# A change to a kernel

A Trainium2 kernel in raw Bass. Each change is traced through the code before it is run; then its result is given, and at the end why.

## The inputs

The reference program's inputs, by name, type and shape:

~~~text
x: float32 [3125, 256]
src: int32 [103125]
dst: int32 [103125]
edge_attr_20: float32 [103125, 20]
edge_weight: float32 [103125]
edge_weight_n2: float32 [103125]
L0_gnn_W: float32 [4, 256, 64]
L0_gnn_att_src: float32 [4, 64]
L0_gnn_att_dst: float32 [4, 64]
L0_gnn_bias: float32 [256]
L1_gnn_Wf1: float32 [20, 256]
L1_gnn_bf1: float32 [256]
L1_gnn_Wf2: float32 [256, 256]
L1_gnn_bf2: float32 [256]
L1_gnn_Wu1: float32 [256, 256]
L1_gnn_bu1: float32 [256]
L1_gnn_Wu2: float32 [256, 256]
L1_gnn_bu2: float32 [256]
L1_gnn_gamma: float32 [256]
L1_gnn_beta: float32 [256]
L2_gnn_gamma: float32 [256]
L2_gnn_beta: float32 [256]
L2_gnn_W_in: float32 [256, 256]
L2_gnn_b_in: float32 [256]
L2_gnn_W_out: float32 [256, 256]
L2_gnn_b_out: float32 [256]
L2_gnn_W_x2i: float32 [512, 512]
L2_gnn_b_x2i: float32 [512]
L2_gnn_W_h2h: float32 [256, 512]
L3_gnn_W_g1: float32 [256, 32]
L3_gnn_as_g1: float32 [32]
L3_gnn_ad_g1: float32 [32]
L3_gnn_b_g1: float32 [32]
L3_gnn_W_g2: float32 [32, 32]
L3_gnn_as_g2: float32 [32]
L3_gnn_ad_g2: float32 [32]
L3_gnn_b_g2: float32 [32]
L3_gnn_W_gf: float32 [32, 32]
L3_gnn_b_gf: float32 [32]
L3_gnn_W_m1: float32 [256, 64]
L3_gnn_b_m1: float32 [64]
L3_gnn_g_m1: float32 [64]
L3_gnn_be_m1: float32 [64]
L3_gnn_W_m2: float32 [64, 64]
L3_gnn_b_m2: float32 [64]
L3_gnn_g_m2: float32 [64]
L3_gnn_be_m2: float32 [64]
L3_gnn_W_m3: float32 [64, 32]
L3_gnn_b_m3: float32 [32]
L3_gnn_g_m3: float32 [32]
L3_gnn_be_m3: float32 [32]
L3_gnn_W_f: float32 [32, 256]
L3_gnn_b_f: float32 [256]
~~~

## The kernel

This version passes the check below. Parts that the changes do not touch are left out, as marked.

~~~python
from contextlib import ExitStack
import concourse.bass as bass
from concourse import mybir
F32 = mybir.dt.float32
BF16 = mybir.dt.bfloat16
F16 = mybir.dt.float16
I32 = mybir.dt.int32
ALU = mybir.AluOpType
ACT = mybir.ActivationFunctionType
AX = mybir.AxisListType.X
N = 3125
E = 103125
D = 256
P = 125
NT = N // P
LANES = 128
EC = 806
TAIL = E - (LANES - 1) * EC
EP, NQ = 816, 204
# ... lines 20 to 26 left out
assert EC - TAIL <= LANES
NB = NT * NT
CT_G = 12
# ... lines 30 to 34 left out
HEADS, FH = 4, 64
G3 = 32
HID, LAT = 64, 32
NSL = 5
NNI = NT // NSL
EPS = 1e-5
BIG = 1e30
SLOPE = 0.2
ROUND = 12582912.0
C_S, C_D, C_W, C_OW, C_REC = 0, 1, 2, 3, 4
QP = 12
S_IDX, S_LO, S_W, S_REC = D, D + 1, D + 2, D + 4
A_PART = (0, 0, 0, 1, 1, 2)
W_PART = (0, 1, 2, 0, 1, 0)
RK = len(A_PART) * (RB + 1)
NW = 5
# ... lines 51 to 57 stand in the diff
GE_C = TG * SLOTS
S2_G = -(-EC // TG)
S2_EARLY = 16 * SLOTS
assert S2_EARLY <= 4 * NT + 7 - SLOTS
S2_LATE = S2_G - 24 * SLOTS
def skewed(eng, turns, slots, stages, tail=0):
    deepest = max(lag for _, lag in stages)
    assert deepest < slots
# ... lines 66 to 87 left out
def gnn_kernel(nc, x, src, dst, edge_attr_20, edge_weight, edge_weight_n2, w, out):
    ctx = ExitStack()
    with ctx:
# ... lines 91 to 105 left out
        d_as = dram("src_scores", (HEADS * NT, P))
# ... lines 107 to 117 left out
        arena = sb("arena", [LANES, AR])
        def view(off, rows, n):
            assert off + n <= AR, (off, n)
            return arena[0:rows, off:off + n]
# ... lines 122 to 144 left out
        o_rec = o_e + 12 * EP
        pos_c = col(3).bitcast(I32).rearrange("p (j q) -> p j q", q=4)
        rec_c = view(o_rec, LANES, EC * C_REC).rearrange("p (e c) -> p e c", c=C_REC)
# ... lines 148 to 150 left out
        assert 1000 + NQ * 8 <= o_e - o_sd
        h1 = view(0, LANES, NT * HEADS * (FH + 1)).rearrange("p (i h f) -> p i h f", h=HEADS, f=FH + 1)
        o_b = NT * HEADS * (FH + 1)
        xs0 = view(o_b, P, NT * D).rearrange("p (i f) -> p i f", f=D)
        o_aux = o_b + NT * D
# ... lines 156 to 174 left out
        wf1 = view(o_wt + 3 * D + 4 * G3, RB + 1, 2 * D).rearrange("p (n f) -> p n f", n=2)
        assert o_wt + 5 * D + 4 * G3 <= o_e + 6 * EP, (o_wt, o_e)
        assert o_wt + 5 * D + 4 * G3 <= o_e + 3 * EP
# ... lines 178 to 188 stand in the diff
        o_tab = o_wt + 5 * D + 4 * G3
        assert o_stage + 3 * PAIRS * P <= o_tab
        tables = view(o_tab, 1, TAB).bitcast(I32)
# ... lines 192 to 200 left out
        assert o_diag <= o_e + 3 * EP
        tjunk = view(o_e + 4 * EP, LANES, NB)
        o_ohw = o_diag + HALF
        ohw = view(o_ohw, LANES, 4 * CT_G * P).rearrange("p (r j a k) -> p r j a k", r=2, j=CT_G, a=2)
# ... lines 205 to 215 stand in the diff
        o_x = o_c + AB
        xs = view(o_x, P, NT * D).rearrange("p (i f) -> p i f", f=D)
# ... lines 218 to 220 left out
        assert o_t + 9 * WD <= o_rec, (o_t + 9 * WD, o_rec)
# ... lines 222 to 224 left out
        r0T = view(0, LANES, 2 * N).rearrange("p (c n) -> p c n", c=2)
        r1T = view(o_r1, LANES, 2 * N).rearrange("p (c n) -> p c n", c=2)
# ... lines 227 to 236 left out
        assert T1 * C_REC + NB <= NT * D
        tables_w = view(o_oh + 2 * F_T * P, 1, TAB).bitcast(I32)
        assert o_oh + 2 * F_T * P + TAB <= o_x
# ... lines 240 to 275 left out
        oring = view(0, P, NSL * D).rearrange("p (s f) -> p s f", s=NSL)
# ... lines 277 to 280 left out
        idn = sb("idn", [LANES, LANES])
        idnb = sb("idnb", [LANES, LANES], BF16)
# ... lines 283 to 288 left out
        neg1, big1 = sb("neg1", [LANES, 1]), sb("big1", [LANES, 1])
# ... lines 290 to 306 left out
        mx = sb("mx", [P, NT, HEADS])
        amx = sb("amx", [P, NT, HEADS])
# ... lines 309 to 321 left out
        TOT = 60
# ... lines 323 to 334 left out
        assert o_w[0] <= 8 * D
# ... lines 336 to 340 left out
        bias0, bias_io, bg = sb("bias0", [P, D]), sb("bias_io", [P, 2 * D]), sb("bg", [P, 2, G3])
        cols = sb("cols", [LANES, 16])
# ... lines 343 to 348 stand in the diff
            return ps[2 + sl % 3]
        def third_at(sl):
# ... lines 351 to 357 left out
        W_RUN = (512 - LANES) // CT_G
        run_w = ps[7][:, LANES:512]
        IN_RUN = 512 // CT_G
        def weights_at(n):
            return 512 * (4 + n // IN_RUN) + CT_G * (n % IN_RUN)
        s = {n: sem(n) for n in """zeroed r_dve r_pe cleared consts in_edges in_ew in_x filled blank_c blank_s w_small w_more w_next  ln_stats link   go pool_go
             cnt_ready prefix_ready sorted_s att_ready parts_in
             r_built r_turn r_tcp r_cnt r_same r_relu r_red      r_end
             q_rec q_part q_sp q_dk q_mm q_mul q_red q_pos  ends_out ends_in tab_made tab_out tab_in
# ... lines 367 to 373 stand in the diff
             wb_oh wb_mm wb_free wb_ev
             table_ready a_mm a_cp""".split()}
        st_c = [sem(f"st_c{n}") for n in range(5)]
        st_w = [sem(f"st_w{n}") for n in range(3)]
        ctl = [sem(f"ct_ld{n}") for n in range(4)]
# ... lines 379 to 386 left out
        def nsem(name):
            if name[1:].isdigit():
                assert int(name[1:]) in NODE[name[0]], name
                return node[name[0]]
            if name not in slot_sem:
                slot_sem[name] = sem(name)
            return slot_sem[name]
        def nbase(name):
            return sum(NT * NODE_RATE.get(f"{name[0]}{k}", 1) for k in NODE[name[0]] if k < int(name[1:]))
        def nwait(eng, name, it, sl, back=0, c=0):
# ... lines 397 to 401 left out
            eng.wait_ge(nsem(name), nbase(name) + r * NSL * it + r * (sl - back) + (c or r))
        def all_tiles(eng, name):
            eng.wait_ge(nsem(name), nbase(name) + NT * NODE_RATE.get(name, 1))
# ... lines 405 to 410 left out
        def tiles(eng, *stages):
            skewed(eng, NNI, NSL, stages)
        def rows_of(i):
            return bass.ds(P * i, P)
        def flat(ap):
            return ap.rearrange("p a f -> p (a f)")
        def tile_no(it, sl):
            return NSL * it + sl
        def by_node(ap):
            return ap.rearrange("(i p) f -> p i f", p=P)
        def turn_wait(eng, semaphore, rate, slots, it, sl, back=0, c=0, base_=0):
# ... lines 422 to 426 left out
        Q_CUT = (0, 4, 24, 60, 96, 132, 168, NQ)
        Q_BATCH = len(Q_CUT) - 1
        FILTERS = EP // GE_C
        GROUPS = NB // PAIRS
        def by_pool(g):
            return g < S2_EARLY or g >= S2_LATE
        def ring_done(sl):
            return 16 * sum(by_pool(k) + min(TG, EC - TG * k) for k in range(sl, S2_G, SLOTS))
# ... lines 435 to 441 stand in the diff
        CT_USE = dict(maxima=(NT, 2), gat0=(NW * NT, 3), sums=(4 * NT, 3), gat1=(NW * NT, 4), gat2=(NW * NT, 4))
        def wait_counts(eng, stage_, q):
# ... lines 444 to 449 left out
            eng.wait_ge(ctl[r], 16 * (earlier + q // CT_USE[stage_][1] + 1))
# ... lines 451 to 462 left out
        def wload(to, frm):
            W_LOADS.append((to, frm))
        def wmore(to, frm):
            W_MORE.append((to, frm))
        def wlate(to, frm):
            W_LATE.append((to, frm))
# ... lines 469 to 509 left out
        def _(sp):
            def by_lane(to, frm, semaphore):
# ... lines 512 to 514 left out
                sp.dma_start(to[127:128, 0:TAIL], frm[(LANES - 1) * EC:E].unsqueeze(0)).then_inc(semaphore, 16)
# ... lines 516 to 523 left out
            for to, frm in W_LOADS:
                sp.dma_start(to, frm).then_inc(s["w_small"], 16)
# ... lines 526 to 534 left out
            for to, frm in W_MORE:
                sp.dma_start(to, frm).then_inc(s["w_more"], 16)
# ... lines 537 to 540 left out
            sp.dma_start(d_as, rows_t[:, 0, :]).then_inc(s["as_out"], 16)
            sp.wait_ge(s["cleared"], 3)
            sp.wait_ge(s["ends_in"], 16)
            sp.dma_start(ends_b, d_ends.rearrange("s d -> (s d)").partition_broadcast(LANES)).then_inc(s["ends_in"], 16)
# ... lines 545 to 570 left out
            for to, frm in W_LATE:
                sp.dma_start(to, frm).then_inc(s["w_next"], 16)
            sp.wait_ge(s["tab_out"], 32)
            sp.dma_start(tables, d_tab).then_inc(s["tab_in"], 16)
            sp.wait_ge(s["as_out"], 16)
            sp.wait_ge(s["scattered_c"], 16 * EC)
            for n in range(12):
# ... lines 578 to 584 stand in the diff
                sp.dma_start(ring_s[:, g % SLOTS, :, :], vf[:, TG * g:TG * (g + 1), :]).then_inc(fst[g % SLOTS], 16)
            def terms_out(n, rows):
                sp.wait_ge(s["ab_copied"], sum(1 if g["H"] == 1 else 2 for g in GAT[:n + 1]))
# ... lines 588 to 593 left out
            def terms_in(n, wn):
# ... lines 595 to 598 left out
                sp.dma_start(g["ab"][wn % 2], v.partition_broadcast(LANES)).then_inc(ab_in[wn % 2], 16)
            def attention_loads(n):
                g = GAT[n]
                for q in range(NW * NT):
# ... lines 603 to 610 left out
                    sp.dma_start(g["ct"][:, r, :], v_ct[:, b, WD * wn:WD * (wn + 1)]).then_inc(ctl[r], 16)
                    if n == 0 and wn == NW - 1 and b == 4:
                        sp.wait_ge(s["g_pre"], (NW - 1) * NT * HEADS)
                        for a, b_ in lanes_of(P):
# ... lines 615 to 621 stand in the diff
                sp.wait_ge(ringed[sl], ring_done(sl))
            all_tiles(sp, "a1")
            for a, b in lanes_of(P):
# ... lines 625 to 636 left out
            for n in range(12):
                cut = slice(n * (T1 // 12), (n + 1) * (T1 // 12))
                sp.dma_start(pay_w.rearrange("p c t -> p t c")[:, cut, :], vc[:, cut, :]).then_inc(s["cb_pay"], 16)
# ... lines 640 to 644 left out
            for r in range(3):
                sp.wait_ge(st_w[r], 16 * len(range(r, GROUPS, 3)))
# ... lines 647 to 653 left out
            for q in range(4 * NT):
# ... lines 655 to 659 left out
                sp.dma_start(a_ring[q % 3][:, 0:n], (v_in, v_out)[way][:, b, a0:a0 + n]).then_inc(ctl[q % 3], 16)
            for n in (1, 2):
                sp.wait_ge(s["as_copied"], n + 1)
                sp.dma_start(d_as[0:NT, :], rows_t[0:NT, 0, :]).then_inc(s["as_out"], 16)
                sp.wait_ge(s["as_out"], 16 * (n + 1))
                sp.dma_start(as3, d_as[0:NT, :].rearrange("i p -> (i p)").partition_broadcast(LANES))\
                  .then_inc(s["as_in"], 16)
# ... lines 667 to 670 left out
                        sp.dma_start(mask3[a:b, i % 4, :], masks[P * i + a:P * i + b, :]).then_inc(mask_in[i % 4], 16)
                terms_out(n, 2 * NT)
                attention_loads(n)
# ... lines 674 to 683 stand in the diff
            done = [0]
            def settle(ins):
                done[0] += 1
# ... lines 687 to 693 left out
            G.memset(idn[:, :], 0.0)
# ... lines 695 to 699 left out
            settle(G.affine_select(out=idn[:, :], in_=idn[:, :], compare_op=ALU.not_equal, fill=1.0,
# ... lines 701 to 771 left out
        def _(act):
            A = nc.scalar.activation
# ... lines 774 to 776 left out
            def turn_copies(g):
                act.wait_ge(s["r_turn"], 2 * g + 1)
                A(flat(sqt[:, 4 * g:4 * g + 4, :]), ps[0], ACT.Copy).then_inc(s["r_tcp"], 1)
# ... lines 780 to 782 left out
                A(flat(dqt[:, g % 3, :, :]), ps[1], ACT.Copy).then_inc(s["r_tcp"], 1)
                act.wait_ge(s["r_cnt"], g + 1)
                A(flat(bt[:, 1 + 4 * g:5 + 4 * g, :]), ps[2 + g % 2][:, 0:4 * NT], ACT.Copy).then_inc(s["r_tcp"], 1)
            def shared(g):
                for z in range(4 * g, 4 * g + 4):
# ... lines 788 to 790 left out
                    A(flat(same[:, z % 3, :, :]), ps[4 + z % 4], ACT.Relu, bias=neg1[:, :]).then_inc(s["r_relu"], 1)
# ... lines 792 to 796 left out
            for n in range(NQ // QP):
# ... lines 798 to 800 left out
                for q in range(4):
                    quarter = slice(32 * q, 32 * (q + 1))
                    A(spread[quarter, n % 2, :, q, :], parts[quarter, n % 2, :, :, :].rearrange("p j k d -> p j (k d)"),
                      ACT.Copy).then_inc(s["q_sp"], 1)
            def normalised(it, sl, to, rows=None):
                i = tile_no(it, sl)
                return A(to, flat((xs if rows is None else rows)[:, bass.ds(i, 1), :]), ACT.Relu,
                         bias=lnb[:, bass.ds(i, 1)], scale=lrstd[:, bass.ds(i, 1)])
            def to_ring(name, freed_by, rows=None):
                def stage_(it, sl):
                    nwait(act, freed_by, it, sl, back=NSL)
                    normalised(it, sl, hs[:, sl, :], rows).then_inc(nsem(name), 1)
                return stage_
            def norm_ready(name, ap):
                wait_once(act, "variance", name)
                A(ap, ap, ACT.Sqrt).then_inc(once["deviation"], 1)
                wait_once(act, "norm", name)
            def table0(it, sl):
# ... lines 819 to 822 left out
                A(flat(asd[0:P, i, :]), ps[3 + sl][0:P, D:TABW], ACT.Copy).then_inc(nsem("o0"), 1)
# ... lines 824 to 827 left out
            A(rows_t[:, 0, :], ps[0][0:HEADS * NT, 0:P], ACT.Copy).then_inc(s["as_copied"], 1)
            act.wait_ge(s["cleared"], 3)
            def attr_copy(it, sl):
                turn_wait(act, s["f_turned"], 1, SLOTS, it, sl)
                turn_wait(act, s["f_hidden"], 1, SLOTS, it, sl, back=2)
                A(rT[:, sl % 2, :], ps[4][0:RK, :], ACT.Copy).then_inc(s["f_tcopied"], 1)
            def silu(it, sl):
# ... lines 835 to 837 left out
                A(hidT[:, sl % 2, 1, :], ps[6], ACT.Silu).then_inc(s["f_act"], 1)
# ... lines 839 to 855 left out
            def begin_counts(m):
                two = [n for n in (2 * m, 2 * m + 1) if n < NB and n % (NT + 1) == 0]
                if not two:
                    A(ps[m % 4], zero1[:, :].to_broadcast([LANES, 512]), ACT.Copy).then_inc(s["cb_free"], 2)
                    return
                for n in (2 * m, 2 * m + 1):
                    frm = diag if n in two else zero1[:, :].to_broadcast([LANES, HALF])
                    last = A(ps[m % 4][:, HALF * (n % 2):HALF * (n % 2 + 1)], frm, ACT.Copy)
                last.then_inc(s["cb_free"], 2)
            def begin_weights(m):
                A(ps[m % 4], zero1[:, :].to_broadcast([LANES, 512]), ACT.Copy).then_inc(s["wb_free"], 2)
            def store_counts(g):
                blk, d0 = divmod(PAIRS * g, NT)
                cut, to = slice(PAIRS * (g % 3), PAIRS * (g % 3 + 1)), slice(P * d0, P * (d0 + PAIRS))
                for v, frm in ((v_ct, stage_c), (v_in, stage_in)):
                    act.dma_start(v[:, blk, to], frm[:, cut, :].rearrange("p b k -> p (b k)")).then_inc(st_c[g % 3], 16)
# ... lines 872 to 875 left out
            def sums_out(ends_, mm, taken, stored_on, each, begin, store, parts):
# ... lines 877 to 879 left out
                for m in range(twos):
# ... lines 881 to 884 left out
                    for n in range(a, z):
                        if n % PAIRS == 0 and n // PAIRS >= 3:
                            act.wait_ge(stored_on[n // PAIRS % 3], 16 * each * (n // PAIRS // 3))
# ... lines 888 to 890 left out
                    for u, v, b in [(a_, z_, 0)] if a_ < z_ else [(a_, a_ + 1, 0), (0, z_, 1)]:
                        for to, c, width in parts:
                            last = A(to[:, u:v, :], sums[:, b:b + v - u, c:c + width], ACT.Copy)
# ... lines 894 to 902 left out
                while stored < GROUPS:
                    store(stored)
                    stored += 1
# ... lines 906 to 932 stand in the diff
                act.wait_ge(s["as_out"], 16 * (n + 1))
                for k in range(2 if n == 0 else 1):
                    rows = HEADS * NT if n == 0 else 2 * NT
                    act.wait_ge(s["ab_turned"], n + 1)
                    A(rows_t[0:rows, k, :], ps[k][0:rows, 0:P], ACT.Copy).then_inc(s["ab_copied"], 1)
            def attention(n):
                g = GAT[n]
                H, F = g["H"], g["F"]
                mm0, out0 = g_steps[n], 2 * NW * sum(x_["H"] for x_ in GAT[:n])
                def scores(q):
                    wn, rest = divmod(q, NT * H)
                    b, h_ = divmod(rest, H)
                    act.wait_ge(s["g_pre"], mm0 + q + 1)
                    one = asd[:, b, h_:h_ + 1] if n == 0 else h3[:, b, G3 + 1:G3 + 2]
                    A(g["e1"][:, q % g["RE"], :], g["e1"][:, q % g["RE"], :], ACT.Exp, bias=one).then_inc(s["g_exp"], 1)
                def sums_out(q):
                    wn, rest = divmod(q, NT * H)
                    b, h_ = divmod(rest, H)
# ... lines 951 to 953 left out
                    for c, (a, z) in enumerate(WCUT):
                        to = g["outT"][0:F + 1, h_, :] if n == 0 else g["outT"][0:F + 1, :]
                        A(to[:, WD * wn + a:WD * wn + z], ps[gat_bank(n, wn, h_, c)][0:F + 1, 0:z - a], ACT.Copy)\
# ... lines 957 to 964 left out
            def h1_(it, sl):
                normalised(it, sl, flat(r1[:, bass.ds(tile_no(it, sl), 1), :])).then_inc(nsem("a1"), 1)
# ... lines 967 to 973 left out
            def agg(it, sl):
                nwait(act, "t2", it, sl, back=NSL)
                A(hs[:, sl, :], flat(r0[:, bass.ds(tile_no(it, sl), 1), :]), ACT.Copy).then_inc(nsem("a2"), 1)
            def silu_u(it, sl):
# ... lines 978 to 980 left out
                A(gu[:, sl, 1, :], second_at(sl)[:, P:2 * P], ACT.Silu, bias=cols[:, 1:2]).then_inc(nsem("b2"), 1)
            def bias_u(it, sl):
                nwait(act, "q2", it, sl)
                for c in range(2):
                    last = A(r1T[:, c, rows_of(tile_no(it, sl))], third_at(sl)[:, c * P:(c + 1) * P], ACT.Identity,
                             bias=cols[:, 2 + c:3 + c])
                last.then_inc(nsem("y2"), 1)
            act.wait_ge(s["e_add"], NG)
            tiles(act, (agg, 0), (silu_u, 2), (bias_u, 3))
            def affine(name, source, freed_by):
                def stage_(it, sl):
                    for f in freed_by:
                        nwait(act, f, it, sl, back=NSL)
                    for c in range(2):
                        last = A(tT[:, sl, c, :], source[:, c, rows_of(tile_no(it, sl))], ACT.Identity,
                                 bias=bsh[:, c:c + 1], scale=bsc[:, c:c + 1])
                    last.then_inc(nsem(name), 1)
# ... lines 998 to 1012 left out
            def gates(it, sl):
                nwait(act, "x4", it, sl)
                nwait(act, "d4", it, sl, back=1)
                for c in range(4):
                    last = A(gT[:, c, :], ps[3 + sl][:, c * P:(c + 1) * P], ACT.Sigmoid if c < 2 else ACT.Tanh,
                             bias=cols[:, 12 + c:13 + c])
                last.then_inc(nsem("g4"), 1)
            tiles(act, (gates, 0))
            def bias_stage(name, got, to, frm, bias):
                def stage_(it, sl):
                    nwait(act, got, it, sl)
                    A(to[:, rows_of(tile_no(it, sl))], frm(sl), ACT.Identity, bias=bias).then_inc(nsem(name), 1)
                return stage_
            def scores_copy(n):
                act.wait_ge(s["as_turned"], n + 1)
                act.wait_ge(s["ab_out"], (0, 32, 48)[n])
                A(rows_t[0:NT, 0, :], ps[0][0:NT, 0:P], ACT.Copy).then_inc(s["as_copied"], 1)
            def norm_relu(n, to, rows):
                norm_ready(f"bn{n}", bsc[0:rows, 0:1])
                A(to, to, ACT.Relu, bias=bsh[0:rows, 0:1], scale=bsc[0:rows, 0:1]).then_inc(once["relu"], 1)
# ... lines 1033 to 1041 left out
            def relu_out(name, freed_by):
                def stage_(it, sl):
                    nwait(act, freed_by, it, sl, back=NSL)
                    A(hs[:, sl, 0:G3], flat(acc3[:, bass.ds(tile_no(it, sl), 1), 0:G3]), ACT.Relu)\
                        .then_inc(nsem(name), 1)
# ... lines 1047 to 1055 left out
            def gf_bias(it, sl):
                nwait(act, "m9", it, sl)
                nwait(act, "f9", it, sl, back=NSL)
                A(tT[0:LAT, sl, 1, :], ps[3 + sl][0:LAT, 256:256 + P], ACT.Identity, bias=cols3[0:LAT, 9:10])\
                    .then_inc(nsem("b9"), 1)
            def out_relu(it, sl):
                nwait(act, "o9", it, sl)
                nwait(act, "y9", it, sl, back=NSL)
                A(hs[:, sl, :], ps[3 + sl][0:P, 0:D], ACT.Relu).then_inc(nsem("w9"), 1)
# ... lines 1065 to 1067 left out
        def _(pe):
# ... lines 1069 to 1123 left out
            for k in range(NQ // 2):
                n, j0 = divmod(2 * k, QP)
# ... lines 1126 to 1133 left out
            def turn(name, got, freed_by, rows=2 * LANES, banks=3):
                def stage_(it, sl):
# ... lines 1136 to 1143 left out
                    last.then_inc(nsem(name), 1)
                return stage_
            def table(name, got, freed_by, wide_w, width):
                def stage_(it, sl):
# ... lines 1148 to 1152 left out
                    last.then_inc(nsem(name), 1)
# ... lines 1154 to 1158 left out
            def scores_turn(n):
                pe.wait_ge(s["as_made"], n + 1)
                rows = HEADS * NT if n == 0 else NT
                frm = abc[:, 0:HEADS if n == 0 else 1, :].rearrange("p h i -> p (h i)")
                nc.tensor.transpose(ps[0][0:rows, 0:P], frm, idn[0:P, 0:P]).then_inc(s["as_turned"], 1)
# ... lines 1164 to 1198 left out
            def pair_counts(it, sl):
# ... lines 1200 to 1202 left out
                for k in range(CT_G // TG):
                    pe.sem_inc(s["go"], 1)
                    pe.wait_ge(s["cb_free"], (words[k] >> FREE_BIT) & (1024 - 1))
                    for j in range(TG):
                        MM(psall[:, bass.ds(half_at(words[k], j), 2 * P)], ohs[:, sl, TG * k + j, :],
                           ohw[:, sl, TG * k + j, :, :].rearrange("p a k -> p (a k)"),
                           start=False, stop=False, skip_group_check=True).then_inc(s["cb_mm"], 1)
            pe.wait_ge(s["tab_in"], 16)
# ... lines 1211 to 1225 stand in the diff
                for k in range(2 if n == 0 else 1):
                    heads = slice(HEADS * k, HEADS * (k + 1)) if n == 0 else slice(0, 2)
                    rows = HEADS * NT if n == 0 else 2 * NT
                    last = nc.tensor.transpose(ps[k][0:rows, 0:P], abc[:, heads, :].rearrange("p h i -> p (h i)"),
                                               idn[0:P, 0:P])
                last.then_inc(s["ab_turned"], 1)
            def attention(n):
                g = GAT[n]
                H, F = g["H"], g["F"]
                out0 = 2 * NW * sum(x_["H"] for x_ in GAT[:n])
                again = 1 if n == 0 else 4
                for q in range(STEPS[n]):
                    wn, rest = divmod(q, NT * H)
                    b, h_ = divmod(rest, H)
                    pe.wait_ge(s["g_mul"], g_steps[n] + q + 1)
                    for c, (a, z) in enumerate(WCUT):
                        if b == 0 and wn >= again:
                            pe.wait_ge(s["g_outT"], out0 + 2 * H * (wn - again) + 2 * h_ + c + 1)
                        rows = g["h"][:, b, h_, 0:F + 1] if n == 0 else g["h"][:, b, 0:F + 1]
                        last = MM(ps[gat_bank(n, wn, h_, c)][0:F + 1, 0:z - a], rows, g["e1"][:, q % g["RE"], a:z],
# ... lines 1246 to 1251 left out
            for i in range(NT):
                if i >= 8:
                    pe.wait_ge(s["g_fin"], i - 7)
                for h_ in range(HEADS):
                    last = nc.tensor.transpose(ps[i % 8][0:P, (FH + 1) * h_:(FH + 1) * (h_ + 1)],
                                               outT[:, h_, P * i:P * (i + 1)], idn[0:FH + 1, 0:FH + 1])
# ... lines 1258 to 1287 left out
            def mlp(name, got, freed_by, weight, source, to):
                def stage_(it, sl):
# ... lines 1290 to 1295 left out
                    last.then_inc(nsem(name), 1)
                return stage_
            def turn_back(name, got, freed_by, at):
                def stage_(it, sl):
# ... lines 1300 to 1304 left out
                    last.then_inc(nsem(name), 1)
# ... lines 1306 to 1327 left out
            def gates(it, sl):
# ... lines 1329 to 1338 left out
                last.then_inc(nsem("x4"), 1)
            pe.wait_ge(s["w_next"], 16 * (len(W_LATE) + 7))
            tiles(pe, (gates, 0), (turn_back("z4", "d4", ("y4", 1), lambda sl: ps[1]), 1))
            def first3(it, sl):
# ... lines 1343 to 1350 left out
                last.then_inc(nsem("m5"), 1)
            tiles(pe, (turn("t5", "a5", "c5", banks=2), 0), (first3, 1))
            def mlp3(name, freed_by, weight, source):
                def stage_(it, sl):
                    nwait(pe, freed_by, it, sl, back=NSL)
                    MM(ps[sl][:, 0:P], weight[:, :], source[:, rows_of(tile_no(it, sl))],
                       start=True, stop=True).then_inc(nsem(name), 1)
# ... lines 1358 to 1376 left out
            def table2(it, sl):
                nwait(pe, "c8", it, sl)
                nwait(pe, "o8", it, sl, back=NSL)
                MM(ps[3 + sl][0:P, 0:G3 + 3], tT[0:G3, sl, 0, :], wg2[:, :], start=True, stop=True)\
                    .then_inc(nsem("m8"), 1)
# ... lines 1382 to 1385 left out
            def latent(it, sl):
                nwait(pe, "c9", it, sl)
                nwait(pe, "w9", it, sl, back=NSL)
                MM(ps[3 + sl][:, 256:256 + P], wgf[:, :], tT[0:G3, sl, 0, :], start=True, stop=True)\
                    .then_inc(nsem("m9"), 1)
            def last3(it, sl):
                nwait(pe, "f9", it, sl)
                MM(ps[3 + sl][0:P, 0:D], onT[:, sl, :], wf[:, :], start=True, stop=True).then_inc(nsem("o9"), 1)
            tiles(pe, (turn("t9", "q9", "c9", G3), 0), (latent, 1), (last3, 2))
        @block.vector
        def _(dve):
            V = nc.vector
            links = [0]
            def link(ins):
                links[0] += 1
                ins.then_inc(s["link"], 1)
                dve.wait_ge(s["link"], links[0])
# ... lines 1403 to 1498 left out
            def sum_columns(n):
                cut = bt[:, 1 + TOT * n:1 + min(TOT * (n + 1), NQ), :]
                return V.tensor_reduce(tot_p[:, n, :], cut.rearrange("p j d -> p d j"), AX, ALU.add)
            def records(n):
                if n == 2:
                    dve.wait_ge(s["in_ew"], 16 * 6)
                at, frm = ((C_S, s_lo), (C_D, d_lo), (C_OW, ew2), (C_W, ew))[n]
# ... lines 1506 to 1575 left out
            def positions(b):
                cut = slice(Q_CUT[b], Q_CUT[b + 1])
# ... lines 1578 to 1592 left out
                V.tensor_copy(pos_c[:, cut, :], v).then_inc(s["q_pos"], 1)
# ... lines 1594 to 1658 left out
            def turn_copy(name, got, freed_by, rows=LANES, chunks=2, banks=3):
                def stage_(it, sl):
                    nwait(dve, got, it, sl)
                    nwait(dve, freed_by, it, sl, back=NSL)
                    V.tensor_copy(tT[0:rows, sl, 0:chunks, :], turned_at(sl, rows, banks)[:, 0:chunks, :])\
                        .then_inc(nsem(name), 1)
# ... lines 1665 to 1689 left out
            def attributes(it, sl):
# ... lines 1691 to 1697 left out
                V.tensor_tensor(rest, whole, part[:, :, 0, :], ALU.subtract).then_inc(s["f_step"], 1)
# ... lines 1699 to 1702 left out
                V.tensor_tensor(part[:, :, 5, :], rest, part[:, :, 3, :], ALU.subtract).then_inc(s["f_step"], 1)
# ... lines 1704 to 1725 left out
            V.tensor_copy(diag[:, 0:P], idn[:, 0:P]).then_inc(s["tab_made"], 1)
            link(V.tensor_copy(iota_p, iota[:, :]))
            def of_tiles(records, n, at, width):
                return records[:, n, bass.ds(at, CT_G)].unsqueeze(2).to_broadcast([LANES, CT_G, width])
            by_s = iota_p.unsqueeze(1).to_broadcast([LANES, CT_G, LANES])
            by_d = iota_p[:, 0:P].unsqueeze(1).to_broadcast([LANES, CT_G, P])
            for n in range(0, W_STEPS, IN_RUN):
                width = CT_G * min(IN_RUN, W_STEPS - n)
                last = V.tensor_copy(psall[:, weights_at(n):weights_at(n) + width],
                                     pay_c[:, C_W, CT_G * n:CT_G * n + width])
            link(last)
            def pair_onehots(n):
                it, sl = divmod(n, 2)
                turn_wait(dve, s["cb_mm"], CT_G, 2, it, sl, back=2, base_=1)
                at = CT_G * n
                V.tensor_tensor(ohd[:, sl, :, :], by_d, of_tiles(pay_c, C_D, at, P), ALU.is_equal)\
                    .then_inc(s["cb_oh"], 1)
                V.tensor_tensor(ohs[:, sl, :, :], by_s, of_tiles(pay_c, C_S, at, LANES), ALU.is_equal)\
                    .then_inc(s["cb_oh"], 1)
                turn_wait(dve, s["cb_oh"], 3, 2, it, sl, c=1)
                weights = psall[:, weights_at(n):weights_at(n) + CT_G]
                V.tensor_tensor(wdd[:, sl, :, :], ohd[:, sl, :, :], weights.unsqueeze(2).to_broadcast([LANES, CT_G, P]),
                                ALU.mult).then_inc(s["cb_oh"], 1)
            for n in range(W_STEPS):
# ... lines 1750 to 1762 stand in the diff
                link(V.scalar_tensor_tensor(m, m, SLOPE, m, ALU.mult, ALU.max))
                V.tensor_tensor(abc[:, 0:H, :].rearrange("p h i -> p i h"), ad, m, ALU.subtract)
                V.scalar_tensor_tensor(abc[:, H:2 * H, :].rearrange("p h i -> p i h"), ad, SLOPE, m,
                                       ALU.mult, ALU.subtract).then_inc(s["ab_made"], 1)
            def attention(n):
                g = GAT[n]
                H = g["H"]
                def scores(q):
                    wn, rest = divmod(q, NT * H)
                    b, h_ = divmod(rest, H)
# ... lines 1773 to 1776 left out
                    V.scalar_tensor_tensor(g["e1"][:, q % g["RE"], :], g["ab"][wn % 2][:, H + h_, :], as2[:, b, h_:h_ + 1],
                                           g["ab"][wn % 2][:, h_, :], ALU.add, ALU.max).then_inc(s["g_pre"], 1)
# ... lines 1779 to 1784 left out
                for q in range(STEPS[n] + 2):
                    if q < STEPS[n]:
                        scores(q)
                    if q >= 2 and q % g["AT_ONCE"] == g["AT_ONCE"] - 1 and g["AT_ONCE"] == 2:
# ... lines 1789 to 1795 stand in the diff
            link(V.tensor_tensor(xs, xs, bias0[:, :].unsqueeze(1).to_broadcast([P, NT, D]), ALU.add))
            def head_rows(i):
# ... lines 1798 to 1802 left out
            for i in range(NT):
# ... lines 1804 to 1806 left out
                for h_ in range(HEADS):
                    part = xs[:, i, h_ * FH:(h_ + 1) * FH]
                    last = V.scalar_tensor_tensor(part, head_rows(i)[:, h_, 0:FH], den[:, i, h_:h_ + 1], part,
# ... lines 1810 to 1846 left out
            def weighed(n):
                if n % W_RUN == 0:
                    width = CT_G * min(W_RUN, W_STEPS - n)
# ... lines 1850 to 1871 left out
            def node_stats(name, got, source, rows=LANES, chunks=2):
                def stage_(it, sl):
                    nwait(dve, got, it, sl)
                    i = tile_no(it, sl)
                    for c in range(chunks):
                        frm = source[:, c, rows_of(i)] if chunks == 2 else source[:, rows_of(i)]
                        last = V.bn_stats(flat(st[0:rows, c, bass.ds(i, 1), :]), frm)
                    last.then_inc(nsem(name), 1)
                return stage_
            def batchnorm(n, stats, gamma, beta, rows=LANES, chunks=2):
# ... lines 1882 to 1891 left out
                V.tensor_tensor(sh, beta, sh, ALU.subtract).then_inc(once["norm"], 1)
            tiles(dve, (turn_copy("c2", "t2", "p2", banks=2), 0), (node_stats("j2", "y2", r1T), 3))
            batchnorm(1, "j2", cols[:, 4:6], cols[:, 6:8])
            def x_add(name, got, at_):
                def stage_(it, sl):
                    nwait(dve, got, it, sl)
                    xt = flat(xs[:, bass.ds(tile_no(it, sl), 1), :])
                    V.tensor_tensor(xt, xt, at_(sl)[0:P, 0:D], ALU.add).then_inc(nsem(name), 1)
# ... lines 1900 to 1903 left out
            def feat_T(it, sl):
                nwait(dve, "t3", it, sl)
                V.tensor_copy(r0T[:, :, rows_of(tile_no(it, sl))], turned_at(sl)).then_inc(nsem("c3"), 1)
            tiles(dve, (feat_T, 0), (node_stats("j3", "c3", r0T), 1))
            batchnorm(2, "j3", cols[:, 8:10], cols[:, 10:12])
            def normed_back(it, sl):
                nwait(dve, "h3", it, sl)
                V.tensor_copy(r0T[:, :, rows_of(tile_no(it, sl))], tT[:, sl, :, :]).then_inc(nsem("v3"), 1)
            def feat_bias(it, sl):
                nwait(dve, "m3", it, sl)
                V.tensor_tensor(fio[:, :, bass.ds(tile_no(it, sl), 1), :].rearrange("p a i f -> p a (i f)"),
                                ps[3 + sl][0:P, :].rearrange("p (a f) -> p a f", a=2),
                                bias_io[:, :].rearrange("p (a f) -> p a f", a=2), ALU.add).then_inc(nsem("f3"), 1)
            tiles(dve, (normed_back, 0), (feat_bias, 1))
            def blend(it, sl):
# ... lines 1919 to 1921 left out
                h_ = r0T[:, :, rows_of(tile_no(it, sl))]
                for c, (a, b, op) in enumerate(((h_, ng, ALU.subtract), (o, ig, ALU.mult), (o, ng, ALU.add))):
                    if c:
                        nwait(dve, "d4", it, sl, c=c)
                    ins = V.tensor_tensor(o, a, b, op).then_inc(nsem("d4"), 1)
# ... lines 1927 to 1929 left out
            def table3(name, got, at_):
                def stage_(it, sl):
                    nwait(dve, got, it, sl)
                    V.tensor_copy(flat(h3[0:P, bass.ds(tile_no(it, sl), 1), :]), at_(sl)[0:P, 0:G3 + 3])\
                        .then_inc(nsem(name), 1)
# ... lines 1935 to 1941 left out
            def maxima3(n, blocks):
                dve.wait_ge(s["as_in"], 16 * (2 + n))
                for i in blocks:
# ... lines 1945 to 1947 left out
                    V.tensor_tensor_reduce(junk3, as3[0:P, :], mask3[:, i % 4, :], 1.0, -3e38,
                                           ALU.subtract, ALU.max, mx[:, i, 0:1]).then_inc(s["g_mx"], 1)
# ... lines 1950 to 1959 left out
            def last_attention(n):
# ... lines 1961 to 1963 left out
                for k, (a, b) in enumerate(((0, 13), (13, NT))):
# ... lines 1965 to 1979 left out
            def blend3(it, sl):
                nwait(dve, "b9", it, sl)
                nwait(dve, "o9", it, sl, back=NSL)
                V.tensor_scalar(tT[0:LAT, sl, 1, :], tT[0:LAT, sl, 1, :], 0.5, None, ALU.mult)\
                    .then_inc(nsem("f9"), 1)
                nwait(dve, "f9", it, sl, c=1)
                V.scalar_tensor_tensor(onT[0:LAT, sl, :], latT[:, rows_of(tile_no(it, sl))], 0.5,
                                       tT[0:LAT, sl, 1, :], ALU.mult, ALU.add).then_inc(nsem("f9"), 1)
# ... lines 1988 to 1994 stand in the diff
_FIRST = ["x", "src", "dst", "edge_attr_20", "edge_weight", "edge_weight_n2"]
_WEIGHTS = (["L0_gnn_" + n for n in ("W", "att_src", "att_dst", "bias")]
# ... lines 1997 to 2001 left out
def kernel(**inputs):
# ... lines 2003 to 2012 left out
    out = nc.dram_tensor("out_0", (N, D), F32, kind="ExternalOutput").ap()
# ... lines 2014 to 2016 left out
~~~

## The check

Each version is built for the chip and then run in the instruction-level simulator with its race detector on. The run must end, and the outputs must be finite and agree with the reference within bounds. A version can fail by a data race, a semaphore race, a deadlock, NaN or inf, wrong values, a read of memory that it has not written, or a refusal by the build. The simulator fills memory that was never written with NaN and refuses most reads of bytes that still belong to an earlier tile.

## Change 1, to the kernel above

~~~diff
--- before.py
+++ after.py
@@ -51,7 +51,9 @@
 WT = NT // NW
 WD = WT * P
 WC = (WD + 1) // 2
-BANKS_S = 7
+MAX_A, MAX_B, MASK_K = 16, 3, 8
+MASKS = -(-NT // MASK_K)
+EVEN = P + P % 2
 HALF = 256
 PAIRS = 5
 F_STEPS, W_STEPS, AHEAD = NG // F_G, T1 // CT_G, 3
@@ -178,11 +180,12 @@
         group_f, bsum = (view(o_rec + EC * C_REC + n * NG, 1, NG) for n in range(2))
         o_ring = o_rec
         ring_s = view(o_ring, LANES, SLOTS * TG * S_REC).rearrange("p (s j c) -> p s j c", s=SLOTS, j=TG)
-        as_b = view(o_b, LANES, HEADS * N).rearrange("p (h n) -> p h n", h=HEADS)
-        o_c = o_b + HEADS * N
+        as_b = view(o_b, LANES, HEADS * NT * EVEN).rearrange("p (h n) -> p h n", h=HEADS)
+        by_block = as_b.rearrange("p h (i k) -> p h i k", k=EVEN)
+        o_c, o_cb = o_b + HEADS * N, o_b + HEADS * NT * EVEN
         pay_c = view(o_b, LANES, T1 * C_REC).rearrange("p (t c) -> p c t", c=C_REC)
         assert T1 * C_REC <= 2 * N
-        o_oh_b = o_c
+        o_oh_b = o_cb
         ohs = view(o_oh_b, LANES, 2 * CT_G * LANES).rearrange("p (r j k) -> p r j k", r=2, j=CT_G)
         o_stage = o_oh_b + 2 * CT_G * LANES
         stage_c = view(o_stage, LANES, 3 * PAIRS * P).rearrange("p (b k) -> p b k", k=P)
@@ -205,11 +208,12 @@
         ohd, wdd = ohw[:, :, :, 0, :], ohw[:, :, :, 1, :]
         stage_in = view(o_ohw + 4 * CT_G * P, LANES, 3 * PAIRS * P).rearrange("p (b k) -> p b k", k=P)
         assert o_ohw + 4 * CT_G * P + 3 * PAIRS * P <= o_rec
-        ctd = view(o_c, LANES, 2 * N).rearrange("p (r s d) -> p r s d", r=2, s=NT)
-        o_m = o_c + 2 * N
-        maskb = view(o_m, P, N).bitcast(BF16).rearrange("p (r n) -> p r n", r=2)
-        mjunk = view(o_m + N, P, N)
-        assert o_m + 2 * N <= o_rec
+        ctd = view(o_cb, LANES, 2 * N).rearrange("p (r s d) -> p r s d", r=2, s=NT)
+        o_m = o_cb + 2 * N
+        mask_s = view(o_m, EVEN, NT * P + 1)[:, 0:NT * P].bitcast(BF16).rearrange("p (r s d) -> p r s d", r=2, s=NT)
+        maskb = view(o_m + N + 1, P, N).bitcast(BF16).rearrange("p (r n) -> p r n", r=2)
+        mjunk = view(o_m + 2 * N + 1, P, MAX_A * EVEN)
+        assert o_m + 2 * N + 1 + MAX_A * EVEN <= o_rec
         outT = view(o_b, FH + 1, HEADS * N).rearrange("p (h n) -> p h n", h=HEADS)
         AB = 2 * HEADS * WD
         ab = [view(o_c + n * AB, LANES, AB).rearrange("p (a d) -> p a d", a=2 * HEADS) for n in range(2)]
@@ -343,6 +347,8 @@
         cols3 = sb("cols3", [HID, 10])
         psall = ctx.enter_context(nc.psum_tensor("psall", [LANES, 8 * 512], F32))
         ps = [psall[:, 512 * n:512 * (n + 1)] for n in range(8)]
+        def half_words(n):
+            return ps[n].bitcast(BF16)
         def turned_at(sl, rows=LANES, banks=3):
             return ps[sl % banks][0:rows, 0:2 * P].rearrange("p (c n) -> p c n", c=2)
         def second_at(sl):
@@ -367,7 +373,7 @@
              scattered_c  as_made as_turned as_copied as_out as_in
                f_turned f_tcopied f_hidden f_act f_mm f_out f_aux f_step
              cb_pay cb_oh  cb_mm cb_free cb_ev as_more
-              x_tr x_mask x_max
+              x_neg x_tr x_cp x_mask x_max
              ab_made ab_turned ab_copied ab_out
              g_pre g_exp g_mul g_mm g_outT g_tr g_fin g_mx g_own0
              e_onehot e_msg e_sum e_add rows_out
@@ -435,7 +441,8 @@
         def ring_count(g):
             return sum(by_pool(k) + min(TG, EC - TG * k) for k in range(g % SLOTS, g + 1, SLOTS))
         def scores_of(h):
-            return d_as[h * NT:(h + 1) * NT, :].rearrange("i p -> (i p)").partition_broadcast(LANES)
+            return d_as[h * NT:(h + 1) * NT, :].partition_broadcast(LANES)
+        OUT0 = [16 * len(range(r, GROUPS, 3)) for r in range(3)] + [32 * len(range(r, NT, 2)) for r in range(2)]
         def masks_out(i):
             return 32 * (i // 2 + 1)
         ab_in = [sem(f"ab_in{n}") for n in range(2)]
@@ -578,7 +585,7 @@
                 cut = slice(n * (T1 // 12), (n + 1) * (T1 // 12))
                 sp.dma_start(pay_c.rearrange("p c t -> p t c")[:, cut, :], vc[:, cut, :]).then_inc(s["cb_pay"], 16)
             for h in (2, 3):
-                sp.dma_start(as_b[:, h, :], scores_of(h)).then_inc(s["as_in"], 16)
+                sp.dma_start(by_block[:, h, :, 0:P], scores_of(h)).then_inc(s["as_in"], 16)
             sp.wait_ge(s["sorted_s"], 1)
             for g in range(S2_EARLY, S2_LATE):
                 sp.wait_ge(ringed[g % SLOTS], 16 * ring_count(g - SLOTS))
@@ -615,7 +622,7 @@
                             sp.dma_start(xs[a:b_], by_node(x)[a:b_]).then_inc(s["in_x"], 16)
             for i in (NT - 2, NT - 1):
                 sp.wait_ge(st_c[3 + i % 2], masks_out(i))
-            sp.wait_ge(s["x_max"], HEADS * NT)
+            sp.wait_ge(s["x_max"], 2 * HEADS * NT)
             terms_out(0, 2 * HEADS * NT)
             attention_loads(0)
             for sl in range(SLOTS):
@@ -674,10 +681,10 @@
             def store(it, sl):
                 nwait(sp, "y9", it, sl)
                 sp.sem_inc(s["go"], 1)
-                sp.dma_start(out[rows_of(tile_no(it, sl)), :], oring[:, sl, :]).then_inc(nsem(f"k3_{sl}"), 16)
+                sp.dma_start(out[rows_of(tile_no(it, sl)), :], oring[:, sl, :]).then_inc(st_c[sl], 16)
             tiles(sp, (store, 0))
             for sl in range(NSL):
-                sp.wait_ge(nsem(f"k3_{sl}"), 16 * NNI)
+                sp.wait_ge(st_c[sl], OUT0[sl] + 16 * NNI)
         @block.gpsimd
         def _(pool):
             G = nc.gpsimd
@@ -906,27 +913,36 @@
             sums_out(ends_i, s["cb_mm"], s["cb_ev"], st_c, 2, begin_counts, store_counts,
                      ((stage_c, 0, P), (stage_in, P, P)))
             for h in (0, 1):
-                act.dma_start(as_b[:, h, :], scores_of(h)).then_inc(s["as_more"], 16)
+                act.dma_start(by_block[:, h, :, 0:P], scores_of(h)).then_inc(s["as_more"], 16)
             for r in range(3):
                 act.wait_ge(st_c[r], 32 * len(range(r, GROUPS, 3)))
             def count_load(i):
                 if i >= 2:
-                    act.wait_ge(s["x_tr"], BANKS_S * (i - 1))
+                    act.wait_ge(s["x_neg"], i - 1)
                 act.dma_start(ctd[:, i % 2, :, :], v_ct[:, :, P * i:P * (i + 1)]).then_inc(ctl[i % 2], 16)
+            def masked(i):
+                act.wait_ge(ctl[i % 2], 16 * (i // 2 + 1))
+                if i >= 2:
+                    act.wait_ge(s["x_cp"], MASKS * (i - 1))
+                A(mask_s[:, i % 2, :, :], ctd[0:EVEN, i % 2, :, :], ACT.Relu, bias=big1[0:EVEN, :], scale=-BIG)\
+                    .then_inc(s["x_neg"], 1)
             count_load(0)
+            count_load(1)
+            masked(0)
             for i in range(NT):
                 if i + 1 < NT:
-                    count_load(i + 1)
+                    masked(i + 1)
+                if i + 2 < NT:
+                    count_load(i + 2)
                 if i >= 2:
                     act.wait_ge(st_c[3 + i % 2], masks_out(i - 2))
-                    act.wait_ge(s["x_max"], HEADS * (i - 1))
-                for k in range(BANKS_S):
-                    width = min(4 * P, N - 4 * P * k)
-                    z = BANKS_S * i + k
-                    act.wait_ge(s["x_tr"], z + 1)
-                    A(maskb[:, i % 2, 4 * P * k:4 * P * k + width], ps[z % 8][0:P, 0:width], ACT.Relu,
-                      bias=big1[0:P, :], scale=-BIG).then_inc(s["x_mask"], 1)
-                act.wait_ge(s["x_mask"], BANKS_S * (i + 1))
+                for k in range(MASKS):
+                    z, cut = MASKS * i + k, slice(MASK_K * P * k, min(MASK_K * P * (k + 1), N))
+                    act.wait_ge(s["x_cp"], z + 1)
+                    n = (cut.stop - cut.start) // P
+                    frm = half_words(5 + z % 3)[0:P, 0:EVEN * n].rearrange("p (n k) -> p n k", k=EVEN)[:, :, 0:P]
+                    A(maskb[:, i % 2, cut].rearrange("p (n k) -> p n k", k=P), frm, ACT.Copy).then_inc(s["x_mask"], 1)
+                act.wait_ge(s["x_mask"], MASKS * (i + 1))
                 for a, b in lanes_of(P):
                     act.dma_start(masks[P * i + a:P * i + b, :], maskb[a:b, i % 2, :]).then_inc(st_c[3 + i % 2], 16)
             def terms_copy(n):
@@ -1211,15 +1227,27 @@
             write_banks(4, s["cb_mm"])
             skewed(pe, T1 // CT_G // 2, 2, [(pair_counts, 0)])
             for i in range(NT):
-                pe.wait_ge(ctl[i % 2], 16 * (i // 2 + 1))
-                for k in range(BANKS_S):
-                    z = BANKS_S * i + k
-                    if z >= 8:
-                        pe.wait_ge(s["x_mask"], z - 7)
-                    for j in range(4 * k, min(4 * k + 4, NT)):
-                        last = nc.tensor.transpose(ps[z % 8][0:P, P * (j % 4):P * (j % 4 + 1)], ctd[0:P, i % 2, j, :],
-                                                   idn[0:P, 0:P])
-                    last.then_inc(s["x_tr"], 1)
+                pe.wait_ge(s["x_neg"], i + 1)
+                def turned_mask(bank, at, j):
+                    return nc.tensor.transpose(half_words(bank)[0:P, EVEN * at:EVEN * (at + 1)], mask_s[:, i % 2, j, :],
+                                               idnb[0:EVEN, 0:EVEN])
+                if i:
+                    pe.wait_ge(s["x_max"], 2 * HEADS * (i - 1) + HEADS)
+                for j in range(MAX_A):
+                    last = turned_mask(j // MASK_K, j % MASK_K, j)
+                last.then_inc(s["x_tr"], 1)
+                if i:
+                    pe.wait_ge(s["x_max"], 2 * HEADS * i)
+                for j in range(MAX_A, NT):
+                    last = turned_mask(2 + (j - MAX_A) // MAX_B, (j - MAX_A) % MAX_B, j)
+                last.then_inc(s["x_tr"], 1)
+                for k in range(MASKS):
+                    z = MASKS * i + k
+                    if z >= 3:
+                        pe.wait_ge(s["x_mask"], z - 2)
+                    for j in range(MASK_K * k, min(MASK_K * (k + 1), NT)):
+                        last = turned_mask(5 + z % 3, j % MASK_K, j)
+                    last.then_inc(s["x_cp"], 1)
             def terms_turn(n):
                 pe.wait_ge(s["ab_made"], n + 1)
                 H = GAT[n]["H"]
@@ -1750,13 +1778,21 @@
                 pair_onehots(n)
             dve.wait_ge(s["as_in"], 32)
             dve.wait_ge(s["as_more"], 32)
+            halves = psall.bitcast(BF16)
+            parts_m = [(halves[0:P, 1024 * b0:1024 * b1].rearrange("p (b k) -> p b k", k=1024)[:, :, 0:EVEN * n],
+                        EVEN * n, j0, j1, to)
+                       for b0, b1, n, j0, j1, to in ((0, 2, MASK_K, 0, MAX_A, mx), (2, 5, MAX_B, MAX_A, NT, amx))]
+            link(V.memset(by_block[:, :, :, P:EVEN], 0.0))
             for i in range(NT):
-                dve.wait_ge(s["x_mask"], BANKS_S * (i + 1))
-                for h_ in range(HEADS):
-                    if i or h_:
-                        dve.wait_ge(s["x_max"], HEADS * i + h_)
-                    V.tensor_tensor_reduce(mjunk, as_b[0:P, h_, :], maskb[:, i % 2, :], 1.0, -3e38,
-                                           ALU.subtract, ALU.max, mx[:, i, h_:h_ + 1]).then_inc(s["x_max"], 1)
+                for n, (masked, each, j0, j1, to) in enumerate(parts_m):
+                    dve.wait_ge(s["x_tr"], 2 * i + n + 1)
+                    cut = slice(EVEN * j0, EVEN * j1)
+                    for h_ in range(HEADS):
+                        if i or n or h_:
+                            dve.wait_ge(s["x_max"], HEADS * (2 * i + n) + h_)
+                        V.tensor_tensor_reduce(mjunk[:, 0:EVEN * (j1 - j0)].rearrange("p (b k) -> p b k", k=each),
+                                               as_b[0:P, h_, cut].rearrange("p (b k) -> p b k", k=each),
+                                               masked, 1.0, -3e38, ALU.subtract, ALU.max, to[:, i, h_:h_ + 1]).then_inc(s["x_max"], 1)
             def bounds(H, ad):
                 m = amx[:, :, 0:H]
                 link(V.tensor_tensor(m, mx[:, :, 0:H], ad, ALU.add))
@@ -1789,7 +1825,8 @@
                         counted(q - 3)
                     if q >= 2 and g["AT_ONCE"] == 1:
                         counted(q - 2)
-            dve.wait_ge(s["x_max"], HEADS * NT)
+            dve.wait_ge(s["x_max"], 2 * HEADS * NT)
+            link(V.tensor_tensor(mx[:, :, :], mx[:, :, :], amx[:, :, :], ALU.max))
             bounds(HEADS, asd[0:P, :, HEADS:2 * HEADS])
             attention(0)
             dve.wait_ge(s["in_x"], 64)
@@ -1988,7 +2025,7 @@
             def x_out(it, sl):
                 nwait(dve, "w9", it, sl)
                 if not first(it):
-                    dve.wait_ge(nsem(f"k3_{sl}"), 16 * it)
+                    dve.wait_ge(st_c[sl], OUT0[sl] + 16 * it)
                 V.tensor_tensor(oring[:, sl, :], flat(xs[:, bass.ds(tile_no(it, sl), 1), :]), hs[:, sl, :], ALU.add)\
                     .then_inc(nsem("y9"), 1)
             tiles(dve, (turn_copy("c9", "t9", "m9", G3, 1), 0), (blend3, 2), (x_out, 3))
~~~

### Trace

**Step 1. The hunks.**
- Constants: `BANKS_S` goes. `MAX_A, MAX_B, MASK_K = 16, 3, 8`, `MASKS` = 4 and `EVEN` = 126 arrive.
- Arena: `as_b` grows to 4·25·126 = 12600 words, with the view `by_block`. `o_cb` = `o_b` + 12600 carries `ohs`, `stage_c` and `ctd`.
- Arena: `mask_s` is new (bf16, two slots), `maskb` moves, and `mjunk` is 2016 words.
- PSUM: `half_words(n)` gives a bf16 view of a bank.
- Semaphores: `x_neg` and `x_cp` are new, and `x_max` now ends at 2·4·25 = 200.
- `scores_of` becomes three-dimensional, and `OUT0` is new.
- SP: loads go into `by_block`, the `x_max` wait changes, and the output stores signal `st_c[sl]` in place of `k3_{sl}`.
- ACT: it makes the masks before the turn (`masked`) and copies them from banks 5 to 7.
- PE: bf16 transposes go to banks 0-1, 2-4 and 5-7.
- DVE: the maxima read PSUM, in two parts to `mx` and `amx`, with a merge. `x_out` waits on `st_c[sl]`.

**Step 2. Arena.** Does the `as_b` load of heads 2 and 3 hit the live `pay_c`? Head 2 starts at 2·3150 = 6300, and `assert T1 * C_REC <= 2 * N` bounds `pay_c` at 6250, so they are disjoint. Head 3 ends at 12600 = `o_cb`, where `ohs` starts. `o_b` is 25·4·65 = 6500. `mjunk` ends at `o_cb` + 6250 + 6250 + 1 + 2016 = 33617. With `o_x` = 19000 + 5000 = 24000, `xs` ends at 30400. The definition of `o_t` is left out, as are those of `o_e`, on which `o_rec` rests, and `o_wt`, so the asserts against `o_rec` and `o_tab` cannot be summed.

**Step 3. Pads.** Who writes column 125 of each score block? `link(V.memset(by_block[:, :, :, P:EVEN], 0.0))` does, after `as_in` 32 and `as_more` 32. On the mask side, column 125 comes from row 125 of `ctd`. `store_counts` sends all rows of `stage_c`, and `count_load` fills all 128, so the row is written. A zero count gives BIG there, and 0 − BIG never wins the maximum.

**Step 4. Transposes.** The input is `mask_s[:, i % 2, j, :]`, 126 × 125 bf16. The identity is 126 × 126 and the output is 125 × 126 bf16. The Trainium skill's PSUM page says 2-byte transposes write pairs as words. Here the count is even and each start is a multiple of 252 bytes, a multiple of 4, so every element lands at its own address. Eight blocks take 2016 bytes, inside a 2048-byte bank. For j = 16..24, (j−16)//3 gives 0..2, which is banks 2, 3 and 4. Slot 1 of `mask_s` starts 6250 bytes in, a multiple of the element size. The lines that fill `idnb` are left out.

**Step 5. DVE operands.** Part A is `[125, 2, 1008]` against `as_b` 0:2016. Part B is `[125, 3, 378]` against 2016:3150 = 1134. Shapes agree, and only one input is in PSUM. Whether the PSUM handle itself takes `psall.bitcast(BF16)` is not shown by a printed line and remains a small build risk.

**Step 6. Semaphores of the maxima.**
- i = 0: PE waits `x_neg` 1, which `masked(0)` gives. `x_tr` reaches 1 then 2. z = 3 waits `x_mask` 1.
- DVE takes `x_max` to 4, then 8.
- i = 1: PE waits `x_max` 4 before banks 0-1 and 8 before banks 2-4. `masked(2)` waits `x_cp` 4, supplied by PE's i = 0 trip, whose only ACT needs are `x_neg` 1 and `x_mask` 1.
- i = 12: PE waits `x_neg` 13, then `x_max` 92 and 96. z = 48 waits `x_mask` 46, which is copy 45, the last user of that bank.
- i = 24: `x_max` 188 and 192, and the end is 200. `masked(24)` waits `x_cp` 92, the end of i = 22.

`count_load(i)` waits `x_neg` i−1, so the old reader of the `ctd` slot has finished. There is no cycle and no shared bank.

**Step 7. Removed waits.** ACT no longer waits `x_max`. DVE no longer reads `maskb`, and the mask DMAs are covered by the `st_c[3 + i % 2]` waits. DVE no longer waits `x_mask`. Can attention matmuls overwrite banks 5-7 during copies 97-99? SP waits for the last mask DMAs, issued after `x_mask` 100, before `terms_out(0, ...)` and the `ab_in` loads. `g_exp` also comes after those copies on ACT. `terms_turn` uses only banks 0 and 1, which the `x_max` chain covers. These are ordered.

**Step 8. Merge.** DVE waits `x_max` 200, then merges `amx` into `mx` under `link`, before `bounds` rewrites `amx`. The values are right.

**Step 9. Output ring.** Does `OUT0` equal what `st_c` holds before the stores? `GROUPS` = 625 // 5 = 125. `store_counts(g)` loops over `v_ct` and `v_in`, and each DMA does `.then_inc(st_c[g % 3], 16)`, so a group adds 32. Groups per r: 42, 42 and 41. The finals are 1344, 1344 and 1312, which ACT's own wait confirms: `act.wait_ge(st_c[r], 32 * len(range(r, GROUPS, 3)))`. `OUT0` has `16 * len(range(r, GROUPS, 3))` = 672, 672, 656, which is half. For slots 3 and 4, 32·13 = 416 and 32·12 = 384 match two mask DMAs per block.

**Step 10. Consequence.** `x_out` at it = 1, sl = 0 waits `st_c[0]` ≥ 672 + 16 = 688. The semaphore has stood at 1344 or more since the counts stage, so this passes at once. At it = 3 it wants 720, and at it = 4 it wants 736; both are vacuous. SP's last wait, 672 + 80 = 752, is vacuous too.

Does anything else order the store's read of `oring[:, 0, :]` before the next DVE write? `y9` orders write to store only. `w9` is ACT's relu, which waits `o9` from PE and `y9` with back=NSL. None of these waits on the store DMA's completion. So DVE's write of trip 1 into slots 0, 1 and 2 is unordered with the trip-0 DMA read of the same bytes. Slots 3 and 4 stay protected: `st_c[3]` wants 416 + 16·it.

**Step 11. Weighing.** The maxima rewrite holds in every printed line. The certain fault is the halved base in `OUT0` for slots 0-2, which leaves the write-after-read on `oring` without a wait on every schedule. The race detector should flag it as two accesses to the same SBUF that nothing orders. Values might still come out right if the DMA wins in time. A semaphore report is less likely, since the waits are simply already met. A build refusal through unseen asserts or the handle's `bitcast` is possible but weaker. The forecast is a data race on `oring`.

Verdict before the run: it fails with a data race (chance of passing: 4 in 100).

### Result

The version failed with a data race.

~~~text
RaceCondition: Single-core race (core 0)
WRITE(arena) without proper synchronization with prior op READ(arena) that updates st_c0 to 1360, but this WRITE only waited on st_c0 >= 1344. The prior op is SDMA packets on HWDGE queue of SP (qSPDynamicHW) engines 0,1,2,3,4 (#1514 on engine 0).
Prior Instruction I-1962 :  SP DMACopy out=[dt.float32@out_0_set:[[256, 125], [1, 256]]] in=[dt.float32@arena_set:[[40320, 125], [1, 256]]] queue=qSPDynamicHW mode=Copy oob_is_err=True cce_op=AluOpType.bypass single_packet=False ant_dge_precooked=True  update:S[st_c0]+=16
Current Instruction I-73823 : DVE TensorTensor wait:S[st_c0]>=688 out=[dt.float32@arena_set:[[40320, 125], [1, 256]]] in=[dt.float32@arena_set+25280:[[40320, 125], [1, 256]], dt.float32@hs_set:[[1280, 125], [1, 256]]] op=AluOpType.add  update:S[node_y]++1
~~~

## Trying a fix

Steps 9 and 10 found this fault. The prior op is the SP store of `oring` slot 0 that takes `st_c0` from 1344 to 1360; the DVE add in `x_out` waits only for 672 + 16 = 688. The first three entries of `OUT0` must count 32 per group.

~~~diff
--- before.py
+++ after.py
@@ -443,5 +443,5 @@
         def scores_of(h):
             return d_as[h * NT:(h + 1) * NT, :].partition_broadcast(LANES)
-        OUT0 = [16 * len(range(r, GROUPS, 3)) for r in range(3)] + [32 * len(range(r, NT, 2)) for r in range(2)]
+        OUT0 = [32 * len(range(r, GROUPS, 3)) for r in range(3)] + [32 * len(range(r, NT, 2)) for r in range(2)]
         def masks_out(i):
             return 32 * (i // 2 + 1)
~~~

The bases become 1344, 1344 and 1312, which match the totals ACT waits for after the counts, so `x_out` in trip 1 waits for 1360 on slot 0 and the last SP wait is 1424. Slots 3 and 4 keep 416 and 384. The run had reached the output stage, so little is left to be hidden. The remaining risk is a left-out increment of an `st_c` semaphore, or wrong values seen only at the end. Chance of passing: 95 in 100.

The patched version passed the check.

The run confirms that the base of 32 per group closes the race and that nothing else fails the check; the patched version was not run on a chip. It cures the fault, gives up no part of the change and adds no order beyond what reuse of the ring and the wait for the last stores need. The forecast's "the last SP wait is 1424" holds for slots 0 and 1 only: slot 2 waits for 1392, and SP's last wait, on slot 4, is for 384 + 80 = 464.

## Why change 1 failed

A wait for at least a count guards only if the count cannot be reached without the guarded increment. Before the change, `k3_{sl}` counted only the stores, so their base was zero. The rule comes from the code's arithmetic; the Trainium skill's DMA page adds that landing is known only from the full completion count. A chip has the same missing order: a late store could send tile 5's rows in tile 0's place. Whether it would was not run.

The trace in hindsight. The forecast of a data race on `oring` was right, and steps 9 and 10 decided it. One label in step 10 is wrong: the wait for 752 is SP's final wait on slots 0 and 1, not its last wait. Slot 2's was for 656 + 80 = 736, also met early, and SP's last wait, on slot 4, was for 464 and not vacuous. The pass of the patched version settles for the simulator the doubts about `psall.bitcast(BF16)`, the unsummed asserts against `o_rec` and `o_tab`, and the `idnb` fill, all of which rested on left-out lines or unseen builder behaviour. The transposes' bf16 layout rested on the skill page, which reports it as measured on trn2; no chip run of this kernel is shown.

To carry over. When a change replaces a semaphore of its own by one used earlier, recount every earlier increment, each DMA inside an inner loop included, and compare the sum with the new base and with existing waits on that semaphore.
